# A change to a kernel

A Trainium2 kernel in raw Bass. Each change is traced through the code before it is run; then its result is given, and at the end why.

## The inputs

From the reference program:

~~~python
kernel_name = 'mk_gnn_ffn_d1_gnn_r32_bd2e38'
~~~

The reference program's inputs, by name, type and shape:

~~~text
x: float32 [3125, 256]
src: int32 [53125]
dst: int32 [53125]
L0_gnn_w: float32 [1]
L0_gnn_W1: float32 [64, 256]
L0_gnn_W2: float32 [32, 64]
L0_gnn_W3: float32 [256, 32]
L0_ffn_gamma: float32 [256]
L0_ffn_beta: float32 [256]
L0_ffn_Wr: float32 [256, 8]
L0_ffn_br: float32 [8]
L0_ffn_W1: float32 [8, 256, 512]
L0_ffn_b1: float32 [8, 512]
L0_ffn_W2: float32 [8, 512, 256]
L0_ffn_b2: float32 [8, 256]
~~~

## The kernel

This version passes the check below. Parts that the changes do not touch are left out, as marked.

~~~python
from contextlib import ExitStack
import concourse.bass as bass
from concourse import mybir
from concourse.alu_op_type import AluOpType as ALU
F32 = mybir.dt.float32
BF16 = mybir.dt.bfloat16
F16 = mybir.dt.float16
I32 = mybir.dt.int32
ACT = mybir.ActivationFunctionType
AX = mybir.AxisListType
P = 128
N = 3125
E = 53125
D = 256
T = 125
NT = N // T
G = 5
NG = NT // G
F1, F2 = 64, 32
EC = E // T
WD = 5
NQ = T // WD
NW = NT * NQ
CH = P
WC = WD * NT
WB = 4
NC = -(-NQ // WB)
MAX_ROUNDS = -(-E // CH)
NX = 8
H = 512
KD, KH = D // P, H // P
NB = (2 * N + NX * (P - 1)) // P
EPS = 1e-5
MAGIC = 12582912.0
BIG = 3.0e38
def build(nc, x, src, dst, gnn_w, gW1, gW2, gW3, gamma, beta, Wr, br, W1, b1, W2, b2, out):
    ctx = ExitStack()
    with ctx:
        def sb(name, shape, dt, where=ctx):
            return where.enter_context(nc.sbuf_tensor(name, shape, dt))
        def sem(name):
            return ctx.enter_context(nc.semaphore(name))
        def ds(start, size):
            return bass.DynSlice(start, size)
        key_dram = nc.dram_tensor("edge_key", [E], F32, kind="Internal").ap()
        kl_dram = nc.dram_tensor("edge_key_lo", [E + CH, 2], F32, kind="Internal").ap()
        tok_dram = nc.dram_tensor("token_rows", [N, D], F32, kind="Internal").ap()
        pair_dram = nc.dram_tensor("pair_rows", [2 * N + NB * P, D], F32, kind="Internal").ap()
        res = sb("res", [T, NT, D], F32)
# ... lines 50 to 52 left out
        ident = sb("ident", [P, P], F32)
# ... lines 54 to 75 left out
        rounds_f = sb("rounds_f", [1, 4], F32)
        rounds_i = sb("rounds_i", [1, 1], I32)
        psum = ctx.enter_context(nc.psum_tensor("psum", [P, 8, 512], F32))
        acc = psum[:, 0:4, :].rearrange("p b c -> p (b c)")
        L = {n: sem("load_" + n) for n in ("edges", "nextrow", "small", "few", "bcast", "experts")}
        x_in = [sem(f"load_x{g}") for g in range(NG)]
        c_pool, c_dve, c_pe = sem("const_pool"), sem("const_dve"), sem("const_pe")
# ... lines 83 to 85 left out
        key_stored, kl_stored = sem("key_stored"), sem("kl_stored")
        e_dve, e_pe, row_got = sem("e_dve"), sem("e_pe"), sem("row_got")
        idx_ready, got_key = sem("idx_ready"), sem("got_key")
        rounds_ready = sem("rounds_ready")
        xn_ready, var_ready, std_ready, zhi, zrest, zmid = (
            sem(n) for n in ("xn_ready", "var_ready", "std_ready", "zhi", "zrest", "zmid"))
        xnT_psum, xnT_sb, z_psum, z_sb = sem("xnT_psum"), sem("xnT_sb"), sem("z_psum"), sem("z_sb")
        res_ready, zsplit = sem("res_ready"), sem("zsplit")
        key_rel, keyT_psum, keyT_sb = sem("key_rel"), sem("keyT_psum"), sem("keyT_sb")
        onehots, win_psum, win_sb = sem("onehots"), sem("win_psum"), sem("win_sb")
# ... lines 96 to 105 left out
        slots_ready, gcol_ready, scol_ready = sem("slots_ready"), sem("gcol_ready"), sem("scol_ready")
        xg_in = [sem(f"xg_in{i}") for i in range(4)]
        xgT_psum, xgT_sb, up_psum, up_sb = sem("xgT_psum"), sem("xgT_sb"), sem("up_psum"), sem("up_sb")
        w1_copied, gelu_sb = sem("w1_copied"), sem("gelu_sb")
        down_psum, down_sb = sem("down_psum"), sem("down_sb")
        scattered = [sem(f"scattered{i}") for i in range(4)]
        fin_in = [sem(f"fin_in{g}") for g in range(NG)]
        fin_half, fin_done, out_stored = sem("fin_half"), sem("fin_done"), sem("out_stored")
        early = ExitStack()
        start_f = sb("start_f", [T, NG], F32, early)
        start_i = sb("start_i", [T, NG], I32, early)
        gath = sb("gath", [T, NG, CH, 2], F32, early)
        keyT = sb("keyT", [P, 2, NW], BF16, early)
        xn = sb("xn", [T, 2, G, D], F32, early)
        stats = sb("stats", [T, NT, 6], F32, early)
        mv = sb("mv", [T, NT, 2], F32, early)
        std = sb("std", [T, NT], F32, early)
        rstd = sb("rstd", [T, NT], F32, early)
        xnT = sb("xnT", [P, G, KD, T], F32, early)
        zres = sb("zres", [T, NT, F1], F32, early)
        z3 = sb("z3", [T, NT, 3, F1], BF16, early)
        gW1_sb = sb("gW1_sb", [F1, D], F32, early)
        gW2_sb = sb("gW2_sb", [F2, F1], F32, early)
        gW3_sb = sb("gW3_sb", [P, 2, F2], F32, early)
        at = sb("at", [T, G, G * P], BF16, early)
        prep = ExitStack()
        edge_i = sb("edge_i", [T, 2, EC], I32, prep)
        next_i = sb("next_i", [T, 1], I32, prep)
        edge_f = sb("edge_f", [T, 2, EC], F32, prep)
        next_f = sb("next_f", [T, 1], F32, prep)
        hi_f = sb("hi_f", [T, EC], F32, prep)
        key_f = sb("key_f", [T, EC], F32, prep)
        kl_f = sb("kl_f", [T, EC, 2], F32, prep)
        inv = sb("inv", [T, 3], F32, prep)
        pad = sb("pad", [1, 2 * CH], F32, prep)
        cnt = sb("cnt", [T, 4, NG], F32, prep)
        row_i = sb("row_i", [T, NG], I32, prep)
        rows = sb("rows", [T, NG, EC], F32, prep)
        junk = sb("junk", [T, EC], F32, prep)
        flag = sb("flag", [P, 2], F32, prep)
        start_row = sb("start_row", [1, NW + 1], F32, prep)
        size_row = sb("size_row", [1, NW], F32, prep)
        prep.close()
        oh_col = sb("oh_col", [P, 2, WC, NQ], BF16, early)
        oh_lo = sb("oh_lo", [P, 2, P, NQ], BF16, early)
        cts = sb("cts", [P, 2, NT, T], BF16, early)
        early.close()
        lt = ExitStack()
        b2_sb = sb("b2_sb", [P, NX, D], F32, lt)
        gidx = sb("gidx", [P, NB], I32, lt)
        sidx = sb("sidx", [P, NB], I32, lt)
# ... lines 157 to 201 left out
        def chain(eng, s):
            st = {"base": 0, "n": 0}
            def done(ins):
                st["n"] += 1
                ins.then_inc(s, 1)
            def settle():
                eng.wait_ge(s, st["base"] + st["n"])
            def start(base):
                st["base"], st["n"] = base, 0
            return done, settle, start, st
        def spread(eng, to, from_, s):
            for p0, p1 in ((0, 112), (112, T)):
                eng.dma_start(to[p0:p1], from_[p0:p1]).then_inc(s, 16)
        AT_DVE = (0, 2, 4)
        AT_ACT = (1, 3)
        LAG = 3
        H3 = (6, 7, 0)
        TURN = (1, 2)
        AFFINE_POOL = 3
        SET = 5
        def at_count(r, kt, g):
            mine = AT_DVE if g in AT_DVE else AT_ACT
            return (at_dve if g in AT_DVE else at_act), (r * NT + kt) * len(mine) + mine.index(g) + 2
        def tok_ready(g):
            return (tok_pool, g + 1) if g < AFFINE_POOL else (tok_dve, g + 1 - AFFINE_POOL)
        def fin(g):
            n = G * 2 * D
            flat = (w1_sb if g < 3 else w2_sb)[0:T].rearrange("p e k h -> p (e k h)")
            return flat[:, (g % 3) * n:(g % 3 + 1) * n].rearrange("p (t d) -> p t d", t=G)
# ... lines 231 to 236 left out
        def _(sp):
            sp.dma_start(edge_i[:, 0, :], dst.rearrange("(p c) -> p c", c=EC)).then_inc(L["edges"], 16)
            sp.dma_start(edge_i[:, 1, :], src.rearrange("(p c) -> p c", c=EC)).then_inc(L["edges"], 16)
            sp.dma_start(next_i[0:T - 1, :], dst.rearrange("(p c) -> p c", c=EC)[1:T, 0:1],
                         allow_slow_non_contiguous=True).then_inc(L["nextrow"], 16)
            sp.dma_start(gW1_sb[:], gW1).then_inc(L["small"], 16)
            sp.dma_start(gW2_sb[:], gW2).then_inc(L["small"], 16)
            sp.dma_start(gW3_sb[:], gW3.rearrange("(a p) f -> p a f", p=P)).then_inc(L["small"], 16)
            sp.dma_start(b1_rows[:], b1.rearrange("e (c p) -> (e c) p", p=P)).then_inc(L["small"], 16)
            for g in range(NG):
                spread(sp, res[:, g * G:(g + 1) * G, :], x_t[:, g * G:(g + 1) * G, :], x_in[g])
            sp.dma_start(wr_sb[:], Wr.rearrange("(a p) e -> p a e", p=P)).then_inc(L["few"], 16)
            sp.dma_start(w_sb[:], gnn_w.rearrange("(a b) -> a b", a=1).broadcast_to([P, 1])).then_inc(L["few"], 16)
            sp.wait_ge(e_dve, 1)
            sp.dma_start(key_dram.rearrange("(p c) -> p c", c=EC), key_f[:]).then_inc(key_stored, 16)
            sp.wait_ge(e_dve, 2)
            sp.dma_start(kl_dram[0:E, :].rearrange("(p c) k -> p (c k)", c=EC),
                         kl_f[:].rearrange("p c k -> p (c k)")).then_inc(kl_stored, 16)
            sp.dma_start(kl_dram[E:E + CH, :].rearrange("(a c) k -> a (c k)", a=1), pad[:]).then_inc(kl_stored, 16)
            sp.wait_ge(got_key, 16 * NG)
            sp.dma_start(w1_sb[:].rearrange("p e k h -> p (e k) h"),
                         W1.rearrange("e (k p) h -> p (e k) h", p=P)).then_inc(L["experts"], 16)
            sp.dma_start(w2_sb[:].rearrange("p e k h -> p (e k) h"),
                         W2.rearrange("e (k p) h -> p (e k) h", p=P)).then_inc(L["experts"], 16)
            sp.wait_ge(y_ready, 1)
            sp.dma_start(gam[:], gamma.rearrange("(a d) -> a d", a=1).broadcast_to([T, D])).then_inc(L["bcast"], 16)
            sp.dma_start(bet[:], beta.rearrange("(a d) -> a d", a=1).broadcast_to([T, D])).then_inc(L["bcast"], 16)
            sp.dma_start(br_sb[:], br.rearrange("(a d) -> a d", a=1).broadcast_to([T, NX])).then_inc(L["bcast"], 16)
            sp.dma_start(b2_sb[:], b2.rearrange("(a e) h -> a e h", a=1).broadcast_to([P, NX, D])).then_inc(L["experts"], 16)
            for g in range(NG):
                sp.wait_ge(*tok_ready(g))
                spread(sp, tok_t[:, g * G:(g + 1) * G, :], tok[:, g * G:(g + 1) * G, :], tok_stored)
            for i in range(4):
                sp.wait_ge(scattered[i], 16 * (NB // 4))
            for g in range(NG):
                spread(sp, fin(g), pair_t[:, g * G:(g + 1) * G, :, :].rearrange("p t k d -> p t (k d)"), fin_in[g])
        def tiles_in_pairs(eng, body):
            with eng.Fori(0, (NT - 1) // 2) as i:
                body(2 * i + 1, 1)
                body(2 * i + 2, 0)
        def all_blocks(eng, body, unrolled=8):
            for b in range(unrolled):
                body(b, b % 4)
            with eng.Fori(unrolled // 4, NB // 4 - 1) as i:
                for j in range(4):
                    body(4 * i + j, j)
            for b in range(NB - 4, NB):
                body(b, b % 4)
        def static(b):
            return isinstance(b, int)
        @block.gpsimd
        def _(pool):
            pool.iota(iota[:], pattern=[[1, P]], base=0, channel_multiplier=0,
                      allow_small_or_imprecise_dtypes=True).then_inc(c_pool, 1)
            pool.iota(part[:], pattern=[[0, 1]], base=0, channel_multiplier=1,
                      allow_small_or_imprecise_dtypes=True).then_inc(c_pool, 1)
            pool.memset(ones[:], 1.0).then_inc(c_pool, 1)
            pool.memset(eps[:], EPS).then_inc(c_pool, 1)
            pool.memset(eps2[:], EPS * EPS).then_inc(c_pool, 1)
            pool.iota(thr[:], pattern=[[NT * T * WD, NG]], base=0, channel_multiplier=NT * WD,
                      allow_small_or_imprecise_dtypes=True).then_inc(c_pool, 1)
            pool.memset(pad[:], -1.0).then_inc(c_pool, 1)
            pool.memset(start_row[:, NW:NW + 1], float(E)).then_inc(c_pool, 1)
            pool.memset(ones16[:], 1.0).then_inc(c_more, 1)
            pool.memset(zeros16[:], 0.0).then_inc(c_more, 1)
            pool.iota(tile1[:], pattern=[[1, NT]], base=1, channel_multiplier=0,
                      allow_small_or_imprecise_dtypes=True).then_inc(c_more, 1)
            pool.iota(ex_m8[:], pattern=[[0, NT], [1, NX]], base=-NX, channel_multiplier=0,
                      allow_small_or_imprecise_dtypes=True).then_inc(c_more, 1)
            pool.iota(count_up[:], pattern=[[1, P], [0, NQ]], base=0, channel_multiplier=0,
                      allow_small_or_imprecise_dtypes=True).then_inc(c_more, 1)
            pool.wait_ge(e_dve, 4)
            pool.wait_ge(key_stored, 16)
            for g in range(NG):
                pool.indirect_dma_start(out=rows[:, g, :], out_offset=None,
                                        in_=key_dram.rearrange("(r c) -> r c", c=EC),
                                        in_offset=bass.IndirectOffsetOnAxis(ap=row_i[:, g:g + 1], axis=0)
                                        ).then_inc(row_got, 16)
            def gather_edges():
                for g in range(NG):
                    pool.indirect_dma_start(out=gath[:, g, :, :].rearrange("p c k -> p (c k)"), out_offset=None,
                                            in_=kl_dram,
                                            in_offset=bass.IndirectOffsetOnAxis(ap=start_i[:, g:g + 1], axis=0)
                                            ).then_inc(got_key, 16)
            pool.wait_ge(idx_ready, 1)
            pool.wait_ge(kl_stored, 32)
            gather_edges()
            for g in range(NG):
                grp = slice(g * G, (g + 1) * G)
                pool.wait_ge(zhi, g + 1)
                pool.tensor_tensor(zres[:, grp, :], z[:, grp, :], z3[:, grp, 0, :], ALU.subtract).then_inc(zrest, 1)
                pool.tensor_tensor(res[:, grp, :], res[:, grp, :], xn[:, g % 2, :, :], ALU.add).then_inc(res_ready, 1)
                pool.wait_ge(zmid, g + 1)
                pool.tensor_tensor(z3[:, grp, 2, :], zres[:, grp, :], z3[:, grp, 1, :], ALU.subtract).then_inc(zsplit, 1)
            pool.wait_ge(rounds_ready, 1)
            n_rounds = pool.value_load(rounds_i[0:1, 0:1], min_val=1, max_val=MAX_ROUNDS)
            with pool.Fori(0, n_rounds) as r:
                pool.wait_ge(idx_ready, r + 2)
                pool.wait_ge(keyT_psum, (r + 1) * 4)
                pool.nop(nofuse=True)
                gather_edges()
            pool.wait_ge(L["bcast"], 48)
            done, settle, start, st = chain(pool, link_affine)
            for g in range(AFFINE_POOL):
                t_ = tok[:, g * G:(g + 1) * G, :]
                pool.wait_ge(tok_norm, g + 1)
                done(pool.tensor_tensor(t_, t_, gam[:].unsqueeze(1).broadcast_to([T, G, D]), ALU.mult))
                settle()
                pool.tensor_tensor(t_, t_, bet[:].unsqueeze(1).broadcast_to([T, G, D]), ALU.add).then_inc(tok_pool, 1)
            def gather_block(b, j):
                pool.tensor_copy(gcol[:, j:j + 1], gidx[:, ds(b, 1)]).then_inc(gcol_ready, 1)
                pool.wait_ge(gcol_ready, b + 1)
                pool.nop(nofuse=True)
                pool.indirect_dma_start(out=xg[:, j, :], out_offset=None, in_=tok_dram,
                                        in_offset=bass.IndirectOffsetOnAxis(ap=gcol[:, j:j + 1], axis=0)
                                        ).then_inc(xg_in[j], 16)
            def gather_ahead(b, j):
                pool.wait_ge(xgT_psum, b + 1)
                gather_block(b + 4, j)
            def scatter_block(b, j):
                pool.wait_ge(down_sb, b + 1)
                pool.tensor_copy(scol[:, j:j + 1], sidx[:, ds(b, 1)]).then_inc(scol_ready, 1)
                pool.wait_ge(scol_ready, b + 1)
                pool.nop(nofuse=True)
                pool.indirect_dma_start(out=pair_dram, out_offset=bass.IndirectOffsetOnAxis(ap=scol[:, j:j + 1], axis=0),
                                        in_=yb[:, j, :], in_offset=None).then_inc(scattered[j], 16)
            def block(b, j):
                if not (static(b) and b >= NB - 4):
                    gather_ahead(b, j)
                if not (static(b) and b < 2):
                    scatter_block(b - 2, (j - 2) % 4)
# ... lines 368 to 377 left out
        def _(act):
            act.wait_ge(c_pe, 1)
            act.copy(gW1T[:].rearrange("p k f -> p (k f)"), psum[:, 7, 0:2 * F1]).then_inc(c_act, 1)
            act.copy(gW2T[:], psum[0:F1, 7, 2 * F1:2 * F1 + F2]).then_inc(c_act, 1)
            act.copy(gW3T[:], psum[0:F2, 7, 160:160 + D]).then_inc(c_act, 1)
            act.copy(b1T[:].rearrange("p e c -> p (e c)"), psum[:, 7, 416:416 + NX * KH]).then_inc(c_act, 1)
            act.copy(rounds_f[0:1, 3:4], eps[0:1, :]).then_inc(at_act, 1)
            def deviation(g):
                act.wait_ge(var_ready, g + 1)
                act.activation(std[:, g * G:(g + 1) * G], mv[:, g * G:(g + 1) * G, 1], ACT.Sqrt,
                               bias=eps[0:T, :]).then_inc(std_ready, 1)
            deviation(0)
            for g in range(NG):
                grp = slice(g * G, (g + 1) * G)
                if g + 1 < NG:
                    deviation(g + 1)
                for t in range(G):
                    act.wait_ge(xnT_psum, g * G + t + 1)
                    act.copy(xnT[:, t, :, :].rearrange("p k n -> p (k n)"), psum[:, t, 0:2 * T]).then_inc(xnT_sb, 1)
                act.wait_ge(z_psum, g + 1)
                zp = psum[0:T, 5 + g % 2, 0:G * F1].rearrange("p (t f) -> p t f", f=F1)
                act.copy(z[:, grp, :], zp).then_inc(z_sb, 1)
                act.copy(z3[:, grp, 0, :], zp).then_inc(zhi, 1)
                act.wait_ge(zrest, g + 1)
                act.copy(z3[:, grp, 1, :], zres[:, grp, :]).then_inc(zmid, 1)
            act.wait_ge(rounds_ready, 1)
            n_rounds = act.value_load(rounds_i[0:1, 0:1], min_val=1, max_val=MAX_ROUNDS)
            with act.Fori(0, n_rounds) as r:
                def window(kt, par, c, first):
                    nd = min(WB * WD, T - c * WB * WD)
                    act.wait_ge(win_psum, 1 + r * NT * NC + kt * NC + c + 1)
                    if c == 0 and not first:
                        act.wait_ge(at_psum, r * NT * G + kt * G - 4)
                    act.copy(cts[:, par, :, WB * WD * c:WB * WD * c + nd],
                             psum[:, 4 + (par + c) % 2, 0:NT * nd].rearrange("p (d h) -> p h d", h=NT)).then_inc(win_sb, 1)
                def copy_at(kt, par, g):
                    act.wait_ge(at_psum, 1 + r * NT * G + kt * G + g + 1)
                    act.wait_ge(applied, SET + r * NT * G + (kt - 1) * G + g + 1)
                    act.copy(at[:, g, :], psum[0:T, 6 + (par + g) % 2, :].bitcast(BF16)[:, 0:G * P]).then_inc(at_act, 1)
                for c in range(NC):
                    window(0, 0, c, True)
                def tile(kt, par):
                    for c in range(NC):
                        if c - 1 in AT_ACT:
                            copy_at(kt - 1, 1 - par, c - 1)
                        window(kt, par, c, False)
# ... lines 424 to 429 left out
            def relu_y(g):
                for h, (t0, t1) in enumerate(halves):
                    act.wait_ge(yT_psum, g * 2 + h + 1)
                    act.activation(y1T[:, t0:t1, :].rearrange("p t n -> p (t n)"), psum[0:F1, 4 + h, 0:(t1 - t0) * T],
                                   ACT.Relu).then_inc(yT_sb, 1)
            def relu_h2(g):
                for h, (t0, t1) in enumerate(halves):
                    act.wait_ge(h2_psum, g * 2 + h + 1)
                    act.activation(h2T[:, t0:t1, :].rearrange("p t n -> p (t n)"), psum[0:F2, 4 + h, 0:(t1 - t0) * T],
                                   ACT.Relu).then_inc(h2_sb, 1)
            def deviation2(g):
                act.wait_ge(tok_var, g + 1)
                act.activation(std_2[:, g * G:(g + 1) * G], mv2[:, g * G:(g + 1) * G, 1], ACT.Sqrt,
                               bias=eps2[0:T, :], scale=1.0 + EPS).then_inc(tok_std, 1)
            def copy_tokT(g):
                for t in range(G):
                    act.wait_ge(tokT_psum, g * G + t + 1)
                    act.copy(tokT[:, t, :, :].rearrange("p k n -> p (k n)"),
                             psum[:, TURN[(g * G + t) % len(TURN)], 0:2 * T]).then_inc(tokT_sb, 1)
# ... lines 449 to 462 left out
            def copy_w1(b, j):
                e = act.value_load(ebi[0:1, ds(b, 1)], min_val=0, max_val=NX - 1)
                if not (static(b) and b < 2):
                    act.wait_ge(up_psum, b - 1)
                act.copy(w1_now[:, j % 2, :, :].rearrange("p k h -> p (k h)"),
                         w1_sb[:, ds(e, 1), :, :].rearrange("p a k h -> p (a k h)")).then_inc(w1_copied, 1)
            copy_w1(0, 0)
            def block(b, j):
                if not (static(b) and b == NB - 1):
                    copy_w1(b + 1, j + 1)
                act.wait_ge(up_sb, b + 1)
                if not (static(b) and b < 2):
                    act.wait_ge(down_psum, b - 1)
                act.activation(hT[:, j % 2, :, :].rearrange("p k n -> p (k n)"),
                               up[:, j % 2, :, :].rearrange("p k n -> p (k n)"), ACT.Gelu).then_inc(gelu_sb, 1)
# ... lines 478 to 483 left out
        def _(pe):
            pe.wait_ge(c_pool, 8)
            pe.wait_ge(c_dve, 2)
            pe.wait_ge(L["small"], 64)
            for k in range(KD):
                pe.transpose(psum[:, 7, k * F1:(k + 1) * F1], gW1_sb[:, k * P:(k + 1) * P], ident[0:F1, 0:F1])
            pe.transpose(psum[0:F1, 7, 2 * F1:2 * F1 + F2], gW2_sb[:], ident[0:F2, 0:F2])
            for k in range(KD):
                last = pe.transpose(psum[0:F2, 7, 160 + k * P:160 + (k + 1) * P], gW3_sb[:, k, :], ident[:])
            last = pe.transpose(psum[:, 7, 416:416 + NX * KH], b1_rows[:], ident[0:NX * KH, 0:NX * KH])
            last.then_inc(c_pe, 1)
            pe.wait_ge(e_dve, 3)
            pe.matmul(psum[:, 6, 0:1], ones[0:T, :], inv[:, 2:3], start=True, stop=True)
            pe.matmul(psum[0:T, 6, P:P + T], key_f[:, 0:1].broadcast_to([T, T]), ident[0:T, 0:T],
                      start=True, stop=True).then_inc(e_pe, 1)
            pe.wait_ge(c_act, 4)
            for g in range(NG):
                for t in range(G):
                    pe.wait_ge(xn_ready, g * G + t + 1)
                    for k in range(KD):
                        last = pe.transpose(psum[:, t, k * T:(k + 1) * T], xn[:, g % 2, t, k * P:(k + 1) * P], ident[0:T, 0:T])
                    last.then_inc(xnT_psum, 1)
                if g == 1:
                    pe.wait_ge(e_dve, 4)
                for t in range(G):
                    pe.wait_ge(xnT_sb, g * G + t + 1)
                    for k in range(KD):
                        last = pe.matmul(psum[0:T, 5 + g % 2, t * F1:(t + 1) * F1], xnT[:, t, k, :], gW1T[:, k, :],
                                         start=(k == 0), stop=(k == KD - 1))
                last.then_inc(z_psum, 1)
                if g >= 1:
                    pe.wait_ge(zhi, g)
            pe.wait_ge(zhi, NG)
            pe.wait_ge(c_more, 5)
            for b in range(4):
                pe.matmul(psum[:, b, :], ones16[0:1, :], zeros16[:], start=True, stop=True).then_inc(applied, 1)
            for s_ in (applied, at_psum, win_psum):
                pe.matmul(psum[:, 5, :], ones16[0:1, :], zeros16[:], start=True, stop=True).then_inc(s_, 1)
            pe.wait_ge(e_dve, 5)
            for g in range(NG):
                last = pe.matmul(psum[0:1, 6 + g // 4, (g % 4) * T:(g % 4 + 1) * T], start_f[:, g:g + 1],
                                 ident[0:T, 0:T], start=True, stop=True)
            last.then_inc(e_pe, 1)
            pe.wait_ge(rounds_ready, 1)
            pe.wait_ge(zsplit, NG)
            n_rounds = pe.value_load(rounds_i[0:1, 0:1], min_val=1, max_val=MAX_ROUNDS)
            with pe.Fori(0, n_rounds) as r:
                pe.wait_ge(key_rel, r + 1)
                pe.wait_ge(got_key, (r + 1) * 16 * NG)
                for a in range(2):
                    for g in range(NG):
                        last = pe.transpose(psum[:, 4 + 2 * a + g // 4, (g % 4) * T:(g % 4 + 1) * T], gath[:, g, :, a],
                                            ident[0:T, 0:T])
                        if g >= 3:
                            last.then_inc(keyT_psum, 1)
                pe.wait_ge(keyT_sb, (r + 1) * 4)
                def window(kt, par, c, early):
                    if c == 0:
                        pe.wait_ge(onehots, (r * NT + kt + 1) * 4)
                    if not early:
                        pe.wait_ge(win_sb, r * NT * NC + kt * NC + c - 1)
                    for q in range(c * WB, min((c + 1) * WB, NQ)):
                        last = pe.matmul(psum[:, 4 + (par + c) % 2, (q % WB) * WC:(q % WB + 1) * WC],
                                         oh_lo[:, par, :, q], oh_col[:, par, :, q], start=True, stop=True)
                    last.then_inc(win_psum, 1)
                def turn(kt, par, g, early):
                    if g == 0:
                        pe.wait_ge(win_sb, r * NT * NC + (kt + 1) * NC)
                    if not (early and g < 2):
                        pe.wait_ge(*at_count(r, kt if g >= 2 else kt - 1, (g - 2) % G))
                    bank = psum[0:T, 6 + (par + g) % 2, :].bitcast(BF16)
# ... lines 555 to 568 left out
                def tile(kt, par):
                    for c in range(NC):
                        if 1 <= c <= G:
                            turn(kt - 1, 1 - par, c - 1, False)
                        window(kt, par, c, False)
                        if c >= 3:
                            apply(kt - 1, c - 3)
                    apply(kt - 1, G - 1)
# ... lines 577 to 584 left out
            def turn_y(g):
                pe.wait_ge(y_ready, g + 1)
                if g >= 1:
                    pe.wait_ge(h2_sb, 2 * g)
                for h, (t0, t1) in enumerate(halves):
                    for t in range(t0, t1):
                        last = pe.transpose(psum[0:F1, 4 + h, (t - t0) * T:(t - t0 + 1) * T], y1[:, g * G + t, :], ident[0:T, 0:T])
                    last.then_inc(yT_psum, 1)
            def second_layer(g):
                for h, (t0, t1) in enumerate(halves):
                    pe.wait_ge(yT_sb, g * 2 + h + 1)
                    pe.matmul(psum[0:F2, 4 + h, 0:(t1 - t0) * T], gW2T[:], y1T[:, t0:t1, :].rearrange("p t n -> p (t n)"),
                              start=True, stop=True).then_inc(h2_psum, 1)
            def third_layer(g):
                for i in range(len(H3)):
                    if g >= 1:
                        pe.wait_ge(h3_used, (g - 1) * len(H3) + i + 1)
                    for t in range(2 * i, min(2 * i + 2, G)):
                        pe.wait_ge(h2_sb, g * 2 + (1 if t < 3 else 2))
                        c = (t % 2) * D
                        last = pe.matmul(psum[0:T, H3[i], c:c + D], h2T[:, t, :], gW3T[:], start=True, stop=True)
                    last.then_inc(h3_psum, 1)
# ... lines 607 to 635 left out
            pe.matmul(psum[0:T, 4, 0:NT * NX], later[0:T, 0:T], selv, start=True, stop=True)
            pe.matmul(psum[:, 5, 0:NT * NX], ones16[0:T, :], selv, start=True, stop=True).then_inc(r_pe, 1)
            pe.matmul(psum[:, 6, 0:2 * NB], ones16[0:1, :], zeros16[:, 0:2 * NB], start=True, stop=True)
            for k in range(2):
# ... lines 640 to 646 left out
            def turn_x(b, j, i):
                pe.wait_ge(xg_in[j], 16 * (i + 1))
                if not (static(b) and b < 2):
                    pe.wait_ge(xgT_sb, b - 1)
                for k in range(KD):
                    last = pe.transpose(psum[:, 6 + j % 2, k * P:(k + 1) * P], xg[:, j, k * P:(k + 1) * P], ident[:])
                last.then_inc(xgT_psum, 1)
# ... lines 654 to 674 left out
            def expert_step(b, j, i):
                if not (static(b) and b == NB - 1):
                    turn_x(b + 1, (j + 1) % 4, i if j < 3 else i + 1)
                up_mm(b, j)
                if not (static(b) and b < 1):
                    down_mm(b - 1, (j - 1) % 4)
# ... lines 681 to 689 left out
        def _(dve):
            done, settle, start, st = chain(dve, link_dve)
            def floor_of(out, in_, add, scale):
                done(dve.tensor_scalar(out, in_, add, scale, ALU.add, ALU.mult))
                settle()
                done(dve.tensor_scalar(out, out, 0.5, MAGIC, ALU.subtract, ALU.add))
                settle()
                done(dve.tensor_scalar(out, out, MAGIC, None, ALU.subtract))
                settle()
            dve.wait_ge(c_pool, 8)
            dve.tensor_scalar(ident[:], iota[:], part[:], None, ALU.is_equal).then_inc(c_dve, 1)
            dve.tensor_scalar(ident16[:], iota[:], part[:], None, ALU.is_equal).then_inc(c_dve, 1)
            dve.tensor_scalar(later[:], iota[:], part[:], None, ALU.is_gt).then_inc(c_dve, 1)
            done(dve.memset(inv[:], 0.0))
            dve.memset(cnt[:], 0.0).then_inc(at_dve, 1)
            dve.wait_ge(L["edges"], 32)
            dve.wait_ge(L["nextrow"], 16)
# ... lines 707 to 710 left out
            floor_of(hi_f[:], edge_f[:, 1, :], 0.5, 1.0 / T)
            dve.scalar_tensor_tensor(key_f[:], edge_f[:, 0, :], float(NT), hi_f[:], ALU.mult, ALU.add).then_inc(e_dve, 1)
            done(dve.tensor_tensor(junk[0:T, 0:EC - 1], edge_f[:, 0, 0:EC - 1], edge_f[:, 0, 1:EC], ALU.is_gt))
            done(dve.scalar_tensor_tensor(kl_f[:, :, 1], hi_f[:], -float(T), edge_f[:, 1, :], ALU.mult, ALU.add))
            done(dve.tensor_tensor(inv[0:T - 1, 1:2], edge_f[0:T - 1, 0, EC - 1:EC], next_f[0:T - 1, :], ALU.is_gt))
            settle()
            done(dve.tensor_reduce(inv[:, 0:1], junk[0:T, 0:EC - 1], AX.X, ALU.add))
            dve.wait_ge(e_dve, 1)
            dve.tensor_copy(kl_f[:, :, 0], key_f[:]).then_inc(e_dve, 1)
            settle()
            dve.tensor_tensor(inv[:, 2:3], inv[:, 0:1], inv[:, 1:2], ALU.add).then_inc(e_dve, 1)
            def moments(g):
                dve.wait_ge(x_in[g], 32)
                for t in range(g * G, (g + 1) * G):
                    done(dve.bn_stats(stats[:, t, :], res[:, t, :]))
                settle()
                for t in range(g * G, (g + 1) * G):
                    last = dve.bn_aggr(mv[:, t, :], stats[:, t, :])
                last.then_inc(var_ready, 1)
            def normalise(g):
                dve.wait_ge(std_ready, g + 1)
                if g >= 2:
                    dve.wait_ge(xnT_psum, (g - 1) * G)
                    dve.wait_ge(res_ready, g - 1)
                done(dve.reciprocal(rstd[:, g * G:(g + 1) * G], std[:, g * G:(g + 1) * G]))
                settle()
                for i, t in enumerate(range(g * G, (g + 1) * G)):
                    dve.tensor_scalar(xn[:, g % 2, i, :], res[:, t, :], mv[:, t, 0:1], rstd[:, t:t + 1],
                                      ALU.subtract, ALU.mult).then_inc(xn_ready, 1)
            dve.wait_ge(e_pe, 1)
            done(dve.tensor_scalar(flag[:, 0:1], psum[:, 6, 0:1], 1.0, None, ALU.min))
            settle()
            done(dve.tensor_scalar(flag[:, 1:2], flag[:, 0:1], -1.0, 1.0, ALU.mult, ALU.add))
            for g in range(NG):
                done(dve.tensor_scalar(rows[:, g, 0:T], psum[0:T, 6, P:P + T], thr[:, g:g + 1], None,
                                       ALU.is_lt, ALU.add, accum_out=cnt[:, 0, g:g + 1]))
            settle()
            done(dve.tensor_scalar(cnt[:, 1, :], cnt[:, 0, :], -1.0, 0.0, ALU.add, ALU.max))
            settle()
            dve.tensor_copy(row_i[:], cnt[:, 1, :]).then_inc(e_dve, 1)
            moments(0)
            moments(1)
            normalise(0)
            moments(2)
            dve.wait_ge(row_got, 16 * NG)
            for g in range(NG):
                done(dve.tensor_scalar(junk[:], rows[:, g, :], thr[:, g:g + 1], None,
                                       ALU.is_lt, ALU.add, accum_out=cnt[:, 2, g:g + 1]))
                settle()
            done(dve.scalar_tensor_tensor(cnt[:, 3, :], cnt[:, 1, :], float(EC), cnt[:, 2, :], ALU.mult, ALU.add))
            settle()
            dve.tensor_scalar(start_f[:], cnt[:, 3, :], flag[0:T, 1:2], None, ALU.mult).then_inc(e_dve, 1)
            dve.wait_ge(e_dve, 5)
            dve.tensor_copy(start_i[:], start_f[:]).then_inc(idx_ready, 1)
            normalise(1)
            for g in range(2, NG):
                if g + 1 < NG:
                    moments(g + 1)
                normalise(g)
            dve.wait_ge(e_pe, 2)
            done(dve.tensor_copy(start_row[:, 0:4 * T], psum[0:1, 6, 0:4 * T]))
            done(dve.tensor_copy(start_row[:, 4 * T:NW], psum[0:1, 7, 0:T]))
            settle()
            done(dve.tensor_tensor(size_row[:], start_row[:, 1:NW + 1], start_row[:, 0:NW], ALU.subtract))
            settle()
            done(dve.tensor_reduce(rounds_f[:, 0:1], size_row[:], AX.X, ALU.max))
            settle()
            done(dve.tensor_scalar(rounds_f[:, 1:2], rounds_f[:, 0:1], flag[0:1, 1:2], None, ALU.mult))
            settle()
            done(dve.scalar_tensor_tensor(rounds_f[:, 0:1], flag[0:1, 0:1], float(E), rounds_f[:, 1:2], ALU.mult, ALU.add))
            settle()
            floor_of(rounds_f[:, 2:3], rounds_f[:, 0:1], CH - 0.5, 1.0 / CH)
            done(dve.tensor_scalar(rounds_f[:, 1:2], rounds_f[:, 2:3], 1.0, None, ALU.max))
            settle()
            dve.tensor_copy(rounds_i[:], rounds_f[:, 1:2]).then_inc(rounds_ready, 1)
            dve.wait_ge(c_more, 5)
            dve.wait_ge(rounds_ready, 1)
            n_rounds = dve.value_load(rounds_i[0:1, 0:1], min_val=1, max_val=MAX_ROUNDS)
            done, settle, start, st = chain(dve, link_round)
            with dve.Fori(0, n_rounds) as r:
                start(r)
                dve.wait_ge(got_key, (r + 1) * 16 * NG)
                dve.tensor_tensor(gath[:, :, :, 0], gath[:, :, :, 0], thr[:].unsqueeze(2).broadcast_to([T, NG, CH]),
                                  ALU.subtract).then_inc(key_rel, 1)
                done(dve.tensor_scalar(start_f[:], start_f[:], float(CH), float(E), ALU.add, ALU.min))
                settle()
                dve.tensor_copy(start_i[:], start_f[:]).then_inc(idx_ready, 1)
                for a in range(2):
                    for i, (w0, w1) in enumerate(((0, 4 * T), (4 * T, NW))):
                        dve.wait_ge(keyT_psum, r * 4 + 2 * a + i + 1)
                        dve.tensor_copy(keyT[:, a, w0:w1], psum[:, 4 + 2 * a + i, 0:w1 - w0]).then_inc(keyT_sb, 1)
                dve.wait_ge(keyT_sb, (r + 1) * 4)
                def onehot(kt, par, i):
                    to, a = (oh_lo, 1) if i < 2 else (oh_col, 0)
                    n0, n1 = ((0, P // 2), (P // 2, P), (0, P // 2), (P // 2, WC))[i]
                    dve.tensor_tensor(to[:, par, n0:n1, :], count_up[:, n0:n1, :],
                                      keyT[:, a, ds(kt * NQ, NQ)].unsqueeze(1).broadcast_to([P, n1 - n0, NQ]),
                                      ALU.is_equal).then_inc(onehots, 1)
                def copy_at(kt, par, g):
                    dve.wait_ge(at_psum, 1 + r * NT * G + kt * G + g + 1)
                    dve.wait_ge(applied, SET + r * NT * G + (kt - 1) * G + g + 1)
                    dve.tensor_copy(at[:, g, :], psum[0:T, 6 + (par + g) % 2, :].bitcast(BF16)[:, 0:G * P]).then_inc(at_dve, 1)
# ... lines 813 to 815 left out
                def tile(kt, par):
                    dve.wait_ge(win_psum, 1 + r * NT * NC + kt * NC)
                    for i in range(4):
                        onehot(kt + 1, 1 - par, i)
                        if i != 1:
                            copy_at(kt - 1, 1 - par, AT_DVE[(0, None, 1, 2)[i]])
                with dve.Fori(0, (NT - 1) // 2 - 1) as i:
                    tile(2 * i + 1, 1)
                    tile(2 * i + 2, 0)
                tile(NT - 2, 1)
                for kt, par in ((NT - 2, 1), (NT - 1, 0)):
                    for g in AT_DVE:
                        copy_at(kt, par, g)
                dve.wait_ge(win_psum, 1 + (r + 1) * NT * NC)
                dve.wait_ge(applied, SET + (r + 1) * NT * G)
                assert st["n"] == 1, st["n"]
            dve.wait_ge(got_key, (n_rounds + 1) * 16 * NG)
            done, settle, start, st = chain(dve, link_late)
            dve.wait_ge(L["few"], 32)
            def y_group(g):
                dve.scalar_tensor_tensor(y1[:, g * G:(g + 1) * G, :].rearrange("p t f -> p (t f)"),
                                         z[:, g * G:(g + 1) * G, :].rearrange("p t f -> p (t f)"), w_sb[0:T, :],
                                         acc[0:T, g * G * F1:(g + 1) * G * F1], ALU.mult, ALU.add).then_inc(y_ready, 1)
            def residual_group(g):
                for i in range(len(H3)):
                    dve.wait_ge(h3_psum, g * len(H3) + i + 1)
                    for t in range(2 * i, min(2 * i + 2, G)):
                        c = (t % 2) * D
                        last = dve.scalar_tensor_tensor(res[:, g * G + t, :], psum[0:T, H3[i], c:c + D], 0.0,
                                                        res[:, g * G + t, :], ALU.max, ALU.add)
                    last.then_inc(h3_used, 1)
                dve.wait_ge(h3_used, (g + 1) * len(H3))
            def moments2(g):
                for t in range(g * G, (g + 1) * G):
                    done(dve.bn_stats(stats2[:, t, :], res[:, t, :]))
                settle()
                for t in range(g * G, (g + 1) * G):
                    last = dve.bn_aggr(mv2[:, t, :], stats2[:, t, :])
                last.then_inc(tok_var, 1)
            def normalise2(g):
                dve.wait_ge(tok_std, g + 1)
                done(dve.reciprocal(rstd2[:, g * G:(g + 1) * G], std_2[:, g * G:(g + 1) * G]))
                settle()
                for t in range(g * G, (g + 1) * G):
                    last = dve.tensor_scalar(tok[:, t, :], res[:, t, :], mv2[:, t, 0:1], rstd2[:, t:t + 1],
                                             ALU.subtract, ALU.mult)
                last.then_inc(tok_norm, 1)
            def affine(g):
                t_ = tok[:, g * G:(g + 1) * G, :]
                dve.wait_ge(tok_norm, g + 1)
                done(dve.tensor_tensor(t_, t_, gam[:].unsqueeze(1).broadcast_to([T, G, D]), ALU.mult))
                settle()
                dve.tensor_tensor(t_, t_, bet[:].unsqueeze(1).broadcast_to([T, G, D]), ALU.add).then_inc(tok_dve, 1)
# ... lines 869 to 883 left out
            def over_experts(v):
                return v.unsqueeze(2).broadcast_to([T, NT, NX])
# ... lines 886 to 900 left out
            largest(1, rt[2][:], top[:, 2, :], top[:, 1, :])
            dve.tensor_tensor(top[:, 3, :], top[:, 2, :], top[:, 0, :], ALU.subtract).then_inc(r_dve, 1)
            dve.tensor_tensor(sel[:], mask[:, 0, :, :], mask[:, 1, :, :], ALU.add).then_inc(r_dve, 1)
            dve.wait_ge(r_act, 1)
# ... lines 905 to 942 left out
            for k in range(2):
                def over(v, n):
                    return v.unsqueeze(1).broadcast_to([T, n, NT])
# ... lines 946 to 949 left out
                dve.tensor_tensor(oh_val[:, k, 1, :, :], oh_blk[:, k, :, :], over(pairno16[:, k, :], NB),
                                  ALU.mult).then_inc(pair_oh, 1)
            done(dve.tensor_tensor(ebt[:], iota[0:1, 0:NB].unsqueeze(2).broadcast_to([1, NB, NX]),
                                   blk[0:1, 1, :].unsqueeze(1).broadcast_to([1, NB, NX]), ALU.is_ge))
# ... lines 954 to 978 left out
            def copy_x(b, j):
                dve.wait_ge(xgT_psum, b + 1)
                if not (static(b) and b < 2):
                    dve.wait_ge(up_psum, b - 1)
                dve.tensor_copy(xgT[:, j % 2, :, :].rearrange("p k n -> p (k n)"), psum[:, 6 + j % 2, 0:D]).then_inc(xgT_sb, 1)
            def add_b1(b, j):
                e = dve.value_load(ebi[0:1, ds(b, 1)], min_val=0, max_val=NX - 1)
                dve.wait_ge(up_psum, b + 1)
                if not (static(b) and b < 2):
                    dve.wait_ge(gelu_sb, b - 1)
                dve.tensor_tensor(up[:, j % 2, :, :], psum[:, j % 2, :].rearrange("p (c n) -> p c n", n=P),
                                  b1T[:, ds(e, 1), :].rearrange("p a c -> p (a c)").unsqueeze(2).broadcast_to([P, KH, P]),
                                  ALU.add).then_inc(up_sb, 1)
            def add_b2(b, j, i):
                e = dve.value_load(ebi[0:1, ds(b, 1)], min_val=0, max_val=NX - 1)
                dve.wait_ge(down_psum, b + 1)
                if not (static(b) and b < 4):
                    dve.wait_ge(scattered[j], 16 * i)
                dve.tensor_tensor(yb[:, j, :], psum[:, 4 + j % 2, 0:D], b2_sb[:, ds(e, 1), :].rearrange("p a h -> p (a h)"),
                                  ALU.add).then_inc(down_sb, 1)
            def expert_step(b, j, i):
                if not (static(b) and b == NB - 1):
                    copy_x(b + 1, (j + 1) % 4)
                add_b1(b, j)
                if not (static(b) and b < 1):
                    add_b2(b - 1, (j - 1) % 4, i if j >= 1 else i - 1)
# ... lines 1005 to 1023 left out
_INS = ['x', 'src', 'dst', 'L0_gnn_w', 'L0_gnn_W1', 'L0_gnn_W2', 'L0_gnn_W3', 'L0_ffn_gamma', 'L0_ffn_beta',
        'L0_ffn_Wr', 'L0_ffn_br', 'L0_ffn_W1', 'L0_ffn_b1', 'L0_ffn_W2', 'L0_ffn_b2']
_OUTS = [((N, D), 'float32')]
def kernel(**inputs):
# ... lines 1028 to 1033 left out
    for name in _INS:
        a = _np.ascontiguousarray(inputs[name])
        arrays[f"in_{name}_dram"] = a
        args.append(nc.dram_tensor(f"in_{name}_dram", a.shape, _mybir.dt.from_np(a.dtype), kind="ExternalInput").ap())
    for i, (shape, dtype) in enumerate(_OUTS):
        dt = _mybir.dt.from_np(_np.dtype(dtype))
        args.append(nc.dram_tensor(f"out_{i}_dram", shape, dt, kind="ExternalOutput").ap())
# ... lines 1041 to 1044 left out
~~~

## The check

Each version is built for the chip and then run in the instruction-level simulator with its race detector on. The run must end, and the outputs must be finite and agree with the reference within bounds. A version can fail by a data race, a semaphore race, a deadlock, NaN or inf, wrong values, a read of memory that it has not written, or a refusal by the build. The simulator fills memory that was never written with NaN and refuses most reads of bytes that still belong to an earlier tile.

## Change 1, to the kernel above

~~~diff
--- before.py
+++ after.py
@@ -112,7 +112,7 @@
         fin_in = [sem(f"fin_in{g}") for g in range(NG)]
         fin_half, fin_done, out_stored = sem("fin_half"), sem("fin_done"), sem("out_stored")
         early = ExitStack()
-        start_f = sb("start_f", [T, NG], F32, early)
+        start_f = sb("start_f", [T, NG + 1], F32, early)
         start_i = sb("start_i", [T, NG], I32, early)
         gath = sb("gath", [T, NG, CH, 2], F32, early)
         keyT = sb("keyT", [P, 2, NW], BF16, early)
@@ -143,8 +143,9 @@
         rows = sb("rows", [T, NG, EC], F32, prep)
         junk = sb("junk", [T, EC], F32, prep)
         flag = sb("flag", [P, 2], F32, prep)
-        start_row = sb("start_row", [1, NW + 1], F32, prep)
-        size_row = sb("size_row", [1, NW], F32, prep)
+        start_row = sb("start_row", [NG, T + 1], F32, prep)
+        size_row = sb("size_row", [NG, T], F32, prep)
+        largest_size = sb("largest_size", [NG, 1], F32, prep)
         prep.close()
         oh_col = sb("oh_col", [P, 2, WC, NQ], BF16, early)
         oh_lo = sb("oh_lo", [P, 2, P, NQ], BF16, early)
@@ -296,7 +297,7 @@
             pool.iota(thr[:], pattern=[[NT * T * WD, NG]], base=0, channel_multiplier=NT * WD,
                       allow_small_or_imprecise_dtypes=True).then_inc(c_pool, 1)
             pool.memset(pad[:], -1.0).then_inc(c_pool, 1)
-            pool.memset(start_row[:, NW:NW + 1], float(E)).then_inc(c_pool, 1)
+            pool.memset(start_f[:, NG:NG + 1], float(E)).then_inc(c_pool, 1)
             pool.memset(ones16[:], 1.0).then_inc(c_more, 1)
             pool.memset(zeros16[:], 0.0).then_inc(c_more, 1)
             pool.iota(tile1[:], pattern=[[1, NT]], base=1, channel_multiplier=0,
@@ -318,16 +319,16 @@
                                             in_=kl_dram,
                                             in_offset=bass.IndirectOffsetOnAxis(ap=start_i[:, g:g + 1], axis=0)
                                             ).then_inc(got_key, 16)
+            def add_normalised(g):
+                grp = slice(g * G, (g + 1) * G)
+                pool.wait_ge(xn_ready, (g + 1) * G)
+                pool.tensor_tensor(res[:, grp, :], res[:, grp, :], xn[:, g % 2, :, :], ALU.add).then_inc(res_ready, 1)
+            add_normalised(0)
             pool.wait_ge(idx_ready, 1)
             pool.wait_ge(kl_stored, 32)
             gather_edges()
-            for g in range(NG):
-                grp = slice(g * G, (g + 1) * G)
-                pool.wait_ge(zhi, g + 1)
-                pool.tensor_tensor(zres[:, grp, :], z[:, grp, :], z3[:, grp, 0, :], ALU.subtract).then_inc(zrest, 1)
-                pool.tensor_tensor(res[:, grp, :], res[:, grp, :], xn[:, g % 2, :, :], ALU.add).then_inc(res_ready, 1)
-                pool.wait_ge(zmid, g + 1)
-                pool.tensor_tensor(z3[:, grp, 2, :], zres[:, grp, :], z3[:, grp, 1, :], ALU.subtract).then_inc(zsplit, 1)
+            for g in range(1, NG):
+                add_normalised(g)
             pool.wait_ge(rounds_ready, 1)
             n_rounds = pool.value_load(rounds_i[0:1, 0:1], min_val=1, max_val=MAX_ROUNDS)
             with pool.Fori(0, n_rounds) as r:
@@ -386,6 +387,9 @@
                 act.wait_ge(var_ready, g + 1)
                 act.activation(std[:, g * G:(g + 1) * G], mv[:, g * G:(g + 1) * G, 1], ACT.Sqrt,
                                bias=eps[0:T, :]).then_inc(std_ready, 1)
+            def copy_mid(g):
+                act.wait_ge(zrest, g + 1)
+                act.copy(z3[:, g * G:(g + 1) * G, 1, :], zres[:, g * G:(g + 1) * G, :]).then_inc(zmid, 1)
             deviation(0)
             for g in range(NG):
                 grp = slice(g * G, (g + 1) * G)
@@ -398,8 +402,9 @@
                 zp = psum[0:T, 5 + g % 2, 0:G * F1].rearrange("p (t f) -> p t f", f=F1)
                 act.copy(z[:, grp, :], zp).then_inc(z_sb, 1)
                 act.copy(z3[:, grp, 0, :], zp).then_inc(zhi, 1)
-                act.wait_ge(zrest, g + 1)
-                act.copy(z3[:, grp, 1, :], zres[:, grp, :]).then_inc(zmid, 1)
+                if g >= 1:
+                    copy_mid(g - 1)
+            copy_mid(NG - 1)
             act.wait_ge(rounds_ready, 1)
             n_rounds = act.value_load(rounds_i[0:1, 0:1], min_val=1, max_val=MAX_ROUNDS)
             with act.Fori(0, n_rounds) as r:
@@ -513,17 +518,21 @@
                 last.then_inc(z_psum, 1)
                 if g >= 1:
                     pe.wait_ge(zhi, g)
+                if g == 0:
+                    pe.wait_ge(e_dve, 5)
+                    pe.matmul(psum[0:NG, 7, 0:T], start_f[:, 0:NG], ident[0:T, 0:T], start=True, stop=True)
+                    pe.matmul(psum[0:NG, 7, T:T + 1], start_f[0:1, 1:NG + 1], ident[0:1, 0:1],
+                              start=True, stop=True).then_inc(e_pe, 1)
+                if g == 1:
+                    pe.wait_ge(e_dve, 6)
+                    pe.matmul(psum[0:1, 7, P:P + NG], largest_size[:], ident[0:NG, 0:NG],
+                              start=True, stop=True).then_inc(e_pe, 1)
             pe.wait_ge(zhi, NG)
             pe.wait_ge(c_more, 5)
             for b in range(4):
                 pe.matmul(psum[:, b, :], ones16[0:1, :], zeros16[:], start=True, stop=True).then_inc(applied, 1)
             for s_ in (applied, at_psum, win_psum):
                 pe.matmul(psum[:, 5, :], ones16[0:1, :], zeros16[:], start=True, stop=True).then_inc(s_, 1)
-            pe.wait_ge(e_dve, 5)
-            for g in range(NG):
-                last = pe.matmul(psum[0:1, 6 + g // 4, (g % 4) * T:(g % 4 + 1) * T], start_f[:, g:g + 1],
-                                 ident[0:T, 0:T], start=True, stop=True)
-            last.then_inc(e_pe, 1)
             pe.wait_ge(rounds_ready, 1)
             pe.wait_ge(zsplit, NG)
             n_rounds = pe.value_load(rounds_i[0:1, 0:1], min_val=1, max_val=MAX_ROUNDS)
@@ -759,21 +768,29 @@
                 settle()
             done(dve.scalar_tensor_tensor(cnt[:, 3, :], cnt[:, 1, :], float(EC), cnt[:, 2, :], ALU.mult, ALU.add))
             settle()
-            dve.tensor_scalar(start_f[:], cnt[:, 3, :], flag[0:T, 1:2], None, ALU.mult).then_inc(e_dve, 1)
+            dve.tensor_scalar(start_f[:, 0:NG], cnt[:, 3, :], flag[0:T, 1:2], None, ALU.mult).then_inc(e_dve, 1)
             dve.wait_ge(e_dve, 5)
-            dve.tensor_copy(start_i[:], start_f[:]).then_inc(idx_ready, 1)
+            dve.tensor_copy(start_i[:], start_f[:, 0:NG]).then_inc(idx_ready, 1)
             normalise(1)
-            for g in range(2, NG):
-                if g + 1 < NG:
-                    moments(g + 1)
-                normalise(g)
             dve.wait_ge(e_pe, 2)
-            done(dve.tensor_copy(start_row[:, 0:4 * T], psum[0:1, 6, 0:4 * T]))
-            done(dve.tensor_copy(start_row[:, 4 * T:NW], psum[0:1, 7, 0:T]))
-            settle()
-            done(dve.tensor_tensor(size_row[:], start_row[:, 1:NW + 1], start_row[:, 0:NW], ALU.subtract))
-            settle()
-            done(dve.tensor_reduce(rounds_f[:, 0:1], size_row[:], AX.X, ALU.max))
+            done(dve.tensor_copy(start_row[:], psum[0:NG, 7, 0:T + 1]))
+            settle()
+            done(dve.tensor_tensor(size_row[:], start_row[:, 1:T + 1], start_row[:, 0:T], ALU.subtract))
+            settle()
+            dve.tensor_reduce(largest_size[:], size_row[:], AX.X, ALU.max).then_inc(e_dve, 1)
+            def rest_of_hi(g):
+                grp = slice(g * G, (g + 1) * G)
+                dve.wait_ge(zhi, g + 1)
+                dve.tensor_tensor(zres[:, grp, :], z[:, grp, :], z3[:, grp, 0, :], ALU.subtract).then_inc(zrest, 1)
+            def rest_of_mid(g):
+                grp = slice(g * G, (g + 1) * G)
+                dve.wait_ge(zmid, g + 1)
+                dve.tensor_tensor(z3[:, grp, 2, :], zres[:, grp, :], z3[:, grp, 1, :], ALU.subtract).then_inc(zsplit, 1)
+            moments(3)
+            normalise(2)
+            rest_of_hi(0)
+            dve.wait_ge(e_pe, 3)
+            done(dve.tensor_reduce(rounds_f[:, 0:1], psum[0:1, 7, P:P + NG], AX.X, ALU.max))
             settle()
             done(dve.tensor_scalar(rounds_f[:, 1:2], rounds_f[:, 0:1], flag[0:1, 1:2], None, ALU.mult))
             settle()
@@ -783,6 +800,15 @@
             done(dve.tensor_scalar(rounds_f[:, 1:2], rounds_f[:, 2:3], 1.0, None, ALU.max))
             settle()
             dve.tensor_copy(rounds_i[:], rounds_f[:, 1:2]).then_inc(rounds_ready, 1)
+            moments(4)
+            normalise(3)
+            rest_of_hi(1)
+            rest_of_mid(0)
+            normalise(4)
+            for g in range(2, NG):
+                rest_of_hi(g)
+                rest_of_mid(g - 1)
+            rest_of_mid(NG - 1)
             dve.wait_ge(c_more, 5)
             dve.wait_ge(rounds_ready, 1)
             n_rounds = dve.value_load(rounds_i[0:1, 0:1], min_val=1, max_val=MAX_ROUNDS)
@@ -792,9 +818,9 @@
                 dve.wait_ge(got_key, (r + 1) * 16 * NG)
                 dve.tensor_tensor(gath[:, :, :, 0], gath[:, :, :, 0], thr[:].unsqueeze(2).broadcast_to([T, NG, CH]),
                                   ALU.subtract).then_inc(key_rel, 1)
-                done(dve.tensor_scalar(start_f[:], start_f[:], float(CH), float(E), ALU.add, ALU.min))
-                settle()
-                dve.tensor_copy(start_i[:], start_f[:]).then_inc(idx_ready, 1)
+                done(dve.tensor_scalar(start_f[:, 0:NG], start_f[:, 0:NG], float(CH), float(E), ALU.add, ALU.min))
+                settle()
+                dve.tensor_copy(start_i[:], start_f[:, 0:NG]).then_inc(idx_ready, 1)
                 for a in range(2):
                     for i, (w0, w1) in enumerate(((0, 4 * T), (4 * T, NW))):
                         dve.wait_ge(keyT_psum, r * 4 + 2 * a + i + 1)
~~~

### Trace

**Step 1. Hunks in diff order.**
- `start_f` becomes [T, NG+1] = [125, 6], 24 bytes per partition instead of 20.
- `start_row` becomes [5, 126], `size_row` [5, 125], and `largest_size` [5, 1] is new. All are in `prep`.
- The eighth `c_pool` increment moves to a memset of `start_f[:, 5:6]`.
- Pool: the z subtractions leave. `add_normalised(g)` waits on `xn_ready` and increments `res_ready`.
- ACT: `copy_mid(g)` is delayed by one group (`zrest`, `zmid`).
- PE: the start matmuls go to bank 7 in g == 0, a `largest_size` transpose goes there in g == 1, and the old block in banks 6 and 7 leaves.
- DVE: the rounds calculation comes earlier, `rest_of_hi` and `rest_of_mid` are added, `moments`/`normalise` are reordered, and `start_f` is sliced to 0:NG.

**Step 2. Space and aliasing.** NW is 25*25 = 625. The old rows took 2504+2500 bytes per partition; the new ones take 504+500+4. `prep` shrinks from about 29956 to 25960 bytes. The tensors laid over it take 12500+12800+12500 = 37800, so the overlay still covers it. `early` grows by 4 bytes. Are prep bytes overwritten while live? The `oh_*` writes come from DVE after `rounds_ready`, `cts` writes later still, and `largest_size` is read by PE before `e_pe` 3, which DVE waits for. That closes it.

**Step 3. Values of the start matmuls.** The first gives [5, 125] = `start_f[:, 0:5]` transposed, in columns 0..124. The second has K=1, M=5, N=1: row g gets `start_f[0, g+1]`, so row 0 gets window 125's start and row 4 gets column 5 = E. The old flat row had the same successor for each window. `start_row[:, 1:126] - start_row[:, 0:125]` is [5, 125], and its row maxima are then transposed to [1, 5] in columns 128..132 and reduced. The result is the same maximum over 625 sizes. Column 5 is written by the Pool memset, the eighth `c_pool`, and PE opens with `pe.wait_ge(c_pool, 8)`. Both operands start at partition 0 and the outputs are fp32 in one bank. Legal.

**Step 4. Bank 7.** Earlier contents are read by ACT before `c_act` 4, for which PE waits. Both start matmuls use `start=True` on disjoint columns with no accumulation, so the cleared bits lose nothing; the Trainium skill's PSUM page says only bits are cleared. DVE reads bank 7 after `e_pe` 2. PE writes it again only after `e_dve` 6, which follows a `settle()` covering the copy. DVE reads columns 128..132 after `e_pe` 3. The next write to bank 7 is in the round loop, behind `rounds_ready`. The z groups use banks 5 and 6, xnT banks 0..4. No collision here. Bank 6 holds the old flag value, read before `e_dve` 4, which g == 1 awaits.

**Step 5. Semaphore counts.** `e_dve`: key_f 1, kl_f 2, inv 3, row_i 4, start_f 5, largest_size 6. `e_pe`: 1, 2, 3. All increments of each come from a single engine in program order. Does a wait get an early meeting? The `e_dve` 6 increment waits for `e_pe` 2, which waits for `e_dve` 5. No.

**Step 6. Deadlock, first trips.** PE g=0 needs `xn_ready` 5 (`normalise(0)`) and `xnT_sb` 5. ACT has run `deviation(0)` and `deviation(1)`, for which `moments(0)` and `moments(1)` suffice. PE then waits for `e_dve` 5. DVE needs `row_got` 80, which Pool issues after `e_dve` 4, ahead of its `add_normalised(0)`. Pool's add needs only `xn_ready` 5. DVE then runs `normalise(1)` and waits for `e_pe` 2, which PE now gives. DVE gives `e_dve` 6.
ACT g=1: `deviation(2)` has `var_ready` 3, then xnT copies 6..10, z, `zhi` 2, and `copy_mid(0)` needing `zrest` 1. DVE's `normalise(2)` needs `std_ready` 3, `xnT_psum` 5 and `res_ready` 1, all available; `rest_of_hi(0)` needs `zhi` 1. PE g=1 gives `e_pe` 3. Open path.

**Step 7. Middle and last trips.** `normalise(3)` needs `std_ready` 4: ACT g=2 starts with `deviation(3)` after `copy_mid(0)`, and `moments(3)` is done. It also needs `res_ready` 2, which needs `xn_ready` 10. `rest_of_hi(1)` needs `zhi` 2 and `rest_of_mid(0)` needs `zmid` 1. `normalise(4)` needs `std_ready` 5, so ACT must leave g=2 through `copy_mid(1)`, which needs `zrest` 2, already given. In the tail, `rest_of_hi(2)` needs `zhi` 3, given before `copy_mid(1)`. `rest_of_hi(3)` needs `zhi` 4, given before `copy_mid(2)`, and `rest_of_hi(4)` needs `zhi` 5, given before `copy_mid(3)`. The final `copy_mid(4)` has `zrest` 5. `zsplit` reaches 5. No cycle.

**Step 8. Data through zres and z3.** Does DVE read its own `zres` stale? `rest_of_mid(g)` waits for `zmid` g+1, which ACT gives after `zrest` g+1, the completion of the write. Closed by `act.wait_ge(zrest, g + 1)`. `z` is copied by ACT just before the `zhi` copy on one FIFO engine, so `zhi` covers it. PE reads z3 behind `zsplit` 5, which orders all three parts.

**Step 9. xn reuse and res.** `add_normalised(g)` waits for 5(g+1) `xn_ready`, so every read of `res` by `normalise(g)` is over. `normalise(g)` for g >= 2 waits for PE's transposes and for `res_ready` g-1, so the slot g%2 is free. For g=4 that is `xnT_psum` 15 and `res_ready` 3.

**Step 10. The transitive wait that left Pool.** Formerly Pool's `zsplit` came after its last `res` add, so PE's `zsplit` wait and all that followed implied it. Now `zsplit` is DVE's. What orders `add_normalised(3)` and `(4)` before `residual_group`? `res_ready` 4 and 5 have no printed wait. The remaining printed path is Pool's own queue: the adds, then `gather_edges()` in the round loop, then `dve.wait_ge(got_key, (n_rounds + 1) * 16 * NG)`, then `y_ready` and onward to `h3_psum`. The gathers are issued from Pool behind the adds. The Trainium skill's GPSIMD page says consecutive Pool instructions are no barrier between the cores, so this order is weaker than a semaphore. The DVE tail sequence that calls `residual_group` is in the left-out lines 869 to 883, where a wait on `res_ready` may stand. This point stays partly open. In time the adds lie a whole round loop of 25 tiles before the residual.

**Step 11. The round loop.** `start_f[:, 0:NG]` is rewritten after PE's reads (`e_pe` 2 was awaited). `start_i` is rewritten after `got_key` for the preceding gather. Column 5 is not read again. Shapes agree at [125, 5].

**Step 12. Weighing.** Values, bank use, counts and waits close. The riskiest new access is the `res` add of groups 3 and 4 against DVE's later read-modify-write. Its printed order is the Pool queue followed by `dve.wait_ge(got_key, (n_rounds + 1) * 16 * NG)`, and a data race there is the chief alternative. The expected result is a pass.

Verdict before the run: it passes the check (chance of passing: 69 in 100).

### Result

The version failed with a data race.

~~~text
RaceCondition: Single-core race (core 0)
WRITE(b2_sb) without proper synchronization with prior op READ(xn) which is Pool instruction #33, but this WRITE is only synchronized with Pool instructions through #31. The current op is SDMA packets on HWDGE queue of SP (qSPDynamicHW) engines 0,1,2,3,4,5,6,7,8,9,10,11,12,13,14,15 (#27 on engine 0).
Prior Instruction I-171 :  PL TensorTensor wait:S[xn_ready]>=25 out=[dt.float32@res_set+5120:[[6400, 125], [1, 1280]]] in=[dt.float32@res_set+5120:[[6400, 125], [1, 1280]], dt.float32@xn_set:[[2560, 125], [1, 1280]]] op=AluOpType.add  update:S[res_ready]++1
Current Instruction I-83 :  SP DMACopy out=[dt.float32@b2_sb_set:[[2048, 128], [1, 2048]]] in=[dt.float32@in_L0_ffn_b2_dram_set:[[0, 128], [1, 2048]]] queue=qSPDynamicHW mode=Copy oob_is_err=True cce_op=AluOpType.bypass single_packet=False ant_dge_precooked=True  update:S[load_experts]+=16
~~~

## Trying a fix

The prior read, Pool #33, is `add_normalised(4)`: `xn_ready` 25, `res` offset 5120 = 20·256, slot 0 of `xn`. The current write is SP's load of `b2_sb`, an `lt` tensor laid over the closed `early` tensors. SP's load follows `y_ready` 1, but DVE's last `res_ready` wait is 3, in `normalise(4)`, which covers Pool only through #31. Step 10 names the lost order, with `res` as its victim; `xn` is lost too. Formerly PE's `zsplit` wait covered Pool's adds; moving `zsplit` to DVE removed that. A later gather's `got_key` does not cover an earlier Pool compute instruction that Pool has not waited for. A repair can await `res_ready` 5. On DVE before the round loop it reaches PE through `key_rel`, SP through `y_ready`, and also protects `residual_group`.

~~~diff
--- before.py
+++ after.py
@@ -810,4 +810,5 @@
                 rest_of_mid(g - 1)
             rest_of_mid(NG - 1)
+            dve.wait_ge(res_ready, NG)
             dve.wait_ge(c_more, 5)
             dve.wait_ge(rounds_ready, 1)
~~~

Five adds give exactly five `res_ready` increments, and none depends on a DVE instruction after `normalise(4)`, so the wait ends. It covers Pool #32 and #33 before `key_rel` and `y_ready`, closing both the `xn` overlay and the `res` update. No count or space total changes. The remaining risk is another order that the moved `zsplit` used to carry, touching a left-out line; the printed users of `zres` and `z3` are covered. Chance of passing: 88 in 100.

The patched version passed the check.

The run confirms that one wait on `res_ready` for 5, placed on DVE before the round loop, removes the race; the patched version was not run on a chip. The patch cures the fault and keeps the whole change. It gives up any overlap of Pool's last `res` adds with DVE's round loop. The same wait orders `residual_group` behind the adds of groups 3 and 4, a point which no run tested alone.

## Why change 1 failed

The overlay follows from the printed sizes. Taken in declaration order without padding, `start_f` 24, `start_i` 20, `gath` 5120 and `keyT` 2500 bytes put `xn` at byte 7664. `b2_sb`, the first tensor of `lt`, is 8192 bytes long, so it covers the first 528 bytes of `xn` slot 0.

Before the change, Pool's last `zsplit` increment came after its last add, and `pe.wait_ge(zsplit, NG)` carried that order on to `y_ready`.

The rule is that the later write must follow a wait on a completion increment that covers the add. That increment may be the add's own, or that of a later Pool compute instruction, as the old `zsplit` was: each core takes its instructions in order, and completion needs all eight cores. The message shows that the gathers' `got_key` did not count as its completion. The GPSIMD page supports this: a core may start a later Pool instruction while other cores are still in an earlier one. The page therefore gives no guarantee for a chip. The whole round loop lies between the two accesses, so actual harm is unclear (not run).

The trace in hindsight. Step 10 came close. It saw that `zsplit` no longer covered Pool's adds, but followed only `res`, never the other operand, `xn`. It named Pool's queue and `got_key` as the remaining path, cited the page that denies such an order, and still let distance in time count; Step 12 then leaned on that path for a pass.

Step 2 checked reuse only of `prep`, and Step 9 treated "the slot g%2 is free" as a matter of `normalise` alone. Neither asked what is laid over `early` after `early.close()`. Step 12's "Values, bank use, counts and waits close" was therefore false.

The `res` hazard of Step 10, against `residual_group`, is not named by the message.

To carry over. When an increment moves from one engine to another, list every access of the old engine that its wait used to cover, reads included. Check each against later tensors allocated over the same bytes, and accept neither Pool queue order nor the semaphore of a later gather, issued before Pool has itself passed a wait for the add or an explicit drain behind it, as proof that a Pool add has finished.
